# A change to a kernel

A Trainium2 kernel in Tile for eight cores. Each change is traced through the code before it is run; then its result is given, and at the end why.

## The inputs

From the reference program:

~~~python
kernel_name = 'mk_adj_resnorm_d1_adj_r2_11efc2'
_drawn_inputs = setup_float32
def setup_float32(seed: int=0):
    np.random.seed(seed)
    _w = jnp.asarray
    def _rec_inputs():
        import jax
        import jax.numpy as jnp
        _gk = jax.random.key(0)
        x = -0.0005207 + 1.001 * jax.random.normal(jax.random.fold_in(_gk, 1), (4096, 256), jnp.float32)
        _w = (1.0 + jnp.arange(4096, dtype=jnp.float32)) ** (-0.5)
        _w = _w / _w.mean()
        _pij = jnp.clip(0.00195312 * _w[:, None] * _w[None, :], 0.0, 1.0)
        _a = jax.random.uniform(jax.random.fold_in(_gk, 2), (4096, 4096)) < _pij
        _af = _a.astype(jnp.float32)
        adj = _af
        return (x, adj)
    x, adj = _rec_inputs()
    def _L0_gnn_setup():
        import jax, jax.numpy as jnp
        import numpy as np
        N = 2048
        INPUT_DIM = 256
        KEY_DIM = 64
        OUT_DIM = 256
        N_HEADS = 8
        def _xavier_normal(key, shape, gain):
            fan_in, fan_out = (shape[-2], shape[-1])
            std = gain * (2.0 / (fan_in + fan_out)) ** 0.5
            return jax.random.normal(key, shape, dtype=jnp.float32) * std
        key = jax.random.key(0)
        kx, ka, kk, kq, kv, ko = jax.random.split(key, 6)
        gain = 2.0 ** 0.5
        node_matrix = jax.random.normal(kx, (N, INPUT_DIM), dtype=jnp.float32)
        adjacency_matrix = jax.random.randint(ka, (N, N), 0, 2).astype(jnp.float32)
        Wks = _xavier_normal(kk, (N_HEADS, INPUT_DIM, KEY_DIM), gain)
        Wqs = _xavier_normal(kq, (N_HEADS, INPUT_DIM, KEY_DIM), gain)
        Wvs = _xavier_normal(kv, (N_HEADS, INPUT_DIM, KEY_DIM), gain)
        Wo = _xavier_normal(ko, (N_HEADS, KEY_DIM, OUT_DIM), gain)
        return {'node_matrix': node_matrix, 'adjacency_matrix': adjacency_matrix, 'Wks': Wks, 'Wqs': Wqs, 'Wvs': Wvs, 'Wo': Wo}
    _L0_gnn_all = _L0_gnn_setup()
    _L0_gnn_in = {k: v for k, v in _L0_gnn_all.items() if k in ('Wks', 'Wqs', 'Wvs', 'Wo')}
    del _L0_gnn_all
    return {'x': x, 'adj': adj, 'L0_gnn_Wks': _L0_gnn_in['Wks'], 'L0_gnn_Wqs': _L0_gnn_in['Wqs'], 'L0_gnn_Wvs': _L0_gnn_in['Wvs'], 'L0_gnn_Wo': _L0_gnn_in['Wo']}
def setup_float32(seed=0):
    import zlib
    import numpy as np
    out = dict(_drawn_inputs(seed))
    spreads = {}
    factors = {}
    for name, (base, spread) in spreads.items():
        noise = np.random.default_rng([zlib.crc32(name.encode()), seed]).standard_normal(out[name].shape)
        drawn = base * np.exp(spread * noise) if base else spread * noise
        out[name] = jnp.asarray(drawn.astype(out[name].dtype))
    for name, factor in factors.items():
        out[name] = (out[name] * factor).astype(out[name].dtype)
    return out
def setup_inputs():
    return {k: jnp.asarray(v).astype(jnp.bfloat16) for k, v in setup_float32(0).items()}
~~~

## The kernel

This version passes the check below.

~~~python
import ml_dtypes
import numpy as np
import concourse.bass as bass
from concourse import mybir
dt = mybir.dt
ALU = mybir.AluOpType
ACTF = mybir.ActivationFunctionType
AX = mybir.AxisListType
BF, F32, I32, U32 = dt.bfloat16, dt.float32, dt.int32, dt.uint32
BIG = 1.0e16
BLOCKS = ((0, 512, 48), (512, 1024, 40), (1536, 1024, 32), (2560, 1024, 24), (3584, 512, 16))
NCAND = sum(b[2] for b in BLOCKS)
TAKE = (11, 9, 6, 6, 0)
NEAR = (30, 24, 20, 18, 12)
NNEAR = sum(NEAR) - 32
PARTS = ((1, 0, 128), (2, 0, 128), (3, 0, 128), (0, 32, 128), (0, 0, 32))
NREST = NCAND - 32
def input_shard_spec():
    return {}
def groups_of_rows():
    deg = np.minimum(256.0 / np.sqrt(1.0 + 8.0 * np.arange(512)), 256.0) + 1.0
    tot, cnt = np.zeros(32), np.zeros((32, 4), int)
    g, k = np.zeros(512, int), np.zeros(512, int)
    for n in range(512):
        free = [l for l in range(32) if cnt[l, n % 4] < 4]
        l = min(free, key=lambda i: (tot[i] + (16 - cnt[i].sum()) * 5.0, i))
        g[n], k[n] = l, cnt[l].sum()
        cnt[l, n % 4] += 1
        tot[l] += deg[n]
    return g, k
def constants():
    bf = ml_dtypes.bfloat16
    g, k = groups_of_rows()
    n = np.arange(512)
    ind = np.zeros((128, 4, 32), np.float32)
    ind[n % 128, n // 128, g] = 2.0 ** (k + 8)
    p = np.arange(128)
    sel = np.zeros((128, 4, 2, 8, 16), np.float32)
    for t in range(4):
        for lq in range(8):
            for kk in range(16):
                sel[p % 32 == 8 * t + lq, t, kk // 8, lq, kk] = 1
    msk = np.zeros((128, 4, 32), np.float32)
    msk[p, p // 32, :] = 1
    rep = np.zeros((128, 8, 8, 16), np.float32)
    for h in range(8):
        rep[p, p // 16, h, p % 16] = -BIG
    ident = np.eye(128, dtype=np.float32)
    bits = np.zeros((128, NCAND + 33), np.int32)
    o = 0
    om = NCAND + 1
    for (start, _, cap), take in zip(BLOCKS, TAKE):
        bits[:, o : o + cap] = 0x40000000 | start // 512
        bits[:, om : om + take] = start + 8 * (p // 32)[:, None]
        o, om = o + cap, om + take
    bits[:, :NCAND] |= (p // 32 << 3)[:, None]
    bits[:, NCAND] = 1 << (p % 8)
    q = 16 * g + k
    rows = np.zeros((128, 10, 4), np.int32)
    for core in range(8):
        rows[q % 128, core, q // 128] = 8 * n + core
    for i, (t, lo, hi) in enumerate(PARTS):
        here = (q // 128 == t) & (q % 128 >= lo) & (q % 128 < hi)
        rows[q[here] % 128 - lo, 8 + i // 4, i % 4] = n[here]
    iota = np.arange(256).reshape(1, 256).astype(bf)
    places = np.broadcast_to(2.0 ** (np.arange(16, dtype=np.float32) + 8), (128, 16))
    first = np.concatenate([ind.reshape(128, -1).astype(bf), ident.astype(bf), rows.reshape(128, -1).view(bf)], 1)
    rest = np.concatenate([a.reshape(128, -1) for a in (sel, msk, rep, places)], 1).astype(bf)
    return first, rest, bits, iota
def kernel(tc, ins, outs):
    nc = tc.nc
    x, adj = ins["x"], ins["adj"]
    wk, wq, wv, wo = (ins["L0_gnn_" + n] for n in ("Wks", "Wqs", "Wvs", "Wo"))
    out = outs[0]
    c_first, c_rest, c_bits, c_iota = constants()
    d_first = nc.inline_tensor(c_first, name="c_first")
    d_rest = nc.inline_tensor(c_rest, name="c_rest")
    d_bits = nc.inline_tensor(c_bits, name="c_bits")
    d_iota = nc.inline_tensor(c_iota, name="c_iota")
    adj_n = adj[:, :].rearrange("(u p r) m -> r p u m", u=4, r=8)
    out_n = out[:, :].rearrange("(n r) d -> n (r d)", r=8)
    with tc.sbuf_pool(name="per", bufs=1) as per:
        first = per.tile([128, c_first.shape[1]], BF, name="first")
        rest = per.tile([128, c_rest.shape[1]], BF, name="rest")
        bits = per.tile([128, NCAND + 33], I32, name="bits")
        iota = per.tile([1, 256], BF, name="iota")
        nodes_q = per.tile([128, 4], I32, name="nodes_q")
        ones = per.tile([128, 32], BF, name="ones")
        eps = per.tile([128, 1], F32, name="eps")
        A = [per.tile([128, 4, cols], BF, name=f"A{b}") for b, (_, cols, _) in enumerate(BLOCKS)]
        xq = per.tile([128, 4, 256], BF, name="xq")
        GT = per.tile([128, 2, 32, 128], BF, name="GT")
        YT = per.tile([128, 2, 8, 512], BF, name="YT")
        wq_s = per.tile([128, 2, 8, 64], BF, name="wq_s")
        wk_s = per.tile([128, 2, 8, 64], BF, name="wk_s")
        wv_s = per.tile([128, 2, 8, 64], BF, name="wv_s")
        wo_s = per.tile([128, 4, 256], BF, name="wo_s")
        nc.vector.memset(ones[:], 1.0)
        nc.vector.memset(eps[:], 1e-5)
        nc.scalar.dma_start(out=first[:], in_=d_first[:, :])
        nc.scalar.dma_start(out=iota[:], in_=d_iota[:, :])
        pid = nc.partition_id()
        nc.scalar.preload_act_table_set("natural_log_exp_and_others")
        def block(b):
            start, cols, _ = BLOCKS[b]
            return nc.sync.dma_start(out=A[b][:], in_=adj_n[bass.ds(pid, 1), :, :, start : start + cols])
        for b in range(4):
            last = block(b)
        with tc.issue_after(last.ins):
            last = nc.sync.dma_start(out=bits[:], in_=d_bits[:, :])
        def later_loads():
            nc.gpsimd.memset(A[4][0:1, 0, 0:1], 0.0)
            start, cols, _ = BLOCKS[4]
            loads = [(A[4][:], adj_n[bass.ds(pid, 1), :, :, start : start + cols])]
            def weights(w, ws):
                for c in range(2):
                    loads.append((ws[:, c, :, :], w[:, c * 128 : (c + 1) * 128, :].rearrange("h d k -> d h k")))
            weights(wk, wk_s)
            weights(wq, wq_s)
            loads.append((rest[:], d_rest[:, :]))
            weights(wv, wv_s)
            loads.append((wo_s[:], wo[:, :, :].rearrange("(a b) k o -> (b k) a o", b=2)))
            before = last
            for to, of in loads:
                with tc.issue_after(before.ins):
                    before = nc.sync.dma_start(out=to, in_=of)
        ind = first[:, 0:128].rearrange("p (u l) -> p u l", u=4)
        ident = first[:, 128:256]
        rows_i = first[:, 256:336].bitcast(I32).rearrange("p (r t) -> p r t", t=4)
        sel = rest[:, 0:1024].rearrange("p (t h f) -> p t h f", t=4, h=2)
        msk = rest[:, 1024:1152].rearrange("p (s r) -> p s r", s=4)
        rep = rest[:, 1152:2176].rearrange("p (l f) -> p l f", l=8)
        bit = bits[:, NCAND : NCAND + 1]
        rows = first[:, 320:336].bitcast(U32)
        every = [per.tile([hi - lo, 8, 256], BF, name=f"every{i}") for i, (_, lo, hi) in enumerate(PARTS)]
        flags = per.tile([128, 8, 16], BF, name="flags")
        class Tail:
            def __init__(self, i, sb, pp, tag="e", bufs=1):
                t, lo, hi = PARTS[i]
                self.tag, self.bufs = tag, bufs
                self.i, self.t, self.lo, self.n, self.sb, self.pp = i, t, lo, hi - lo, sb, pp
            def heads(self):
                q = 128 * self.t + self.lo
                self.pz = self.pp.tile([128, 4, 128], F32, name="pz", tag=self.tag, bufs=self.bufs)
                for a in range(4):
                    for b in range(2):
                        for c in range(2):
                            nc.tensor.matmul(self.pz[64 * b : 64 * b + 64, a, 0 : self.n], lhsT=wv_s[:, c, 2 * a + b, :], rhs=YT[:, c, 2 * a + b, q : q + self.n], start=c == 0, stop=c == 1)
            def heads_out(self, copy=nc.scalar.copy):
                self.ZT = self.sb.tile([128, 4, 128], BF, name="ZT", bufs=2)
                copy(self.ZT[:, :, 0 : self.n], self.pz[:, :, 0 : self.n])
            def residual(self):
                self.po = self.pp.tile([128, 256], F32, name="po", tag=self.tag, bufs=self.bufs)[0 : self.n, :]
                nc.tensor.matmul(self.po, lhsT=ident[:, self.lo : self.lo + self.n], rhs=xq[:, self.t, :], start=True, stop=False)
            def outputs(self):
                for a in range(4):
                    nc.tensor.matmul(self.po, lhsT=self.ZT[:, a, 0 : self.n], rhs=wo_s[:, a, :], start=False, stop=a == 3)
            def moments(self):
                st = self.sb.tile([128, 6], F32, name="bst", bufs=2)[0 : self.n, :]
                self.mv = self.sb.tile([128, 2], F32, name="mv", bufs=2)[0 : self.n, :]
                nc.vector.bn_stats(out=st, in_=self.po)
                nc.vector.bn_aggr(out=self.mv, in_=st)
            def root(self):
                self.rs = rs = self.sb.tile([128, 2], F32, name="rs", bufs=2)[0 : self.n, :]
                nc.scalar.activation(rs[:, 0:1], self.mv[:, 1:2], ACTF.Ln, bias=eps[0 : self.n, :])
                nc.scalar.activation(rs[:, 1:2], rs[:, 0:1], ACTF.Exp, scale=-0.5)
            def center(self):
                self.ctr = self.sb.tile([128, 256], F32, name="ctr")[0 : self.n, :]
                nc.vector.tensor_scalar(self.ctr, self.po, self.mv[:, 0:1], None, ALU.subtract)
            def scaled(self):
                self.mine = self.sb.tile([128, 256], BF, name="mine", bufs=5)[0 : self.n, :]
                nc.vector.tensor_scalar(self.mine, self.ctr, self.rs[:, 1:2], None, ALU.mult)
            def norm(self):
                self.mine = self.sb.tile([128, 256], BF, name="mine", bufs=5)[0 : self.n, :]
                nc.vector.tensor_scalar(self.mine, self.po, self.mv[:, 0:1], self.rs[:, 1:2], ALU.subtract, ALU.mult)
        def send(t, cc):
            cc.remote_dma_broadcast_einops(every[t.i][:], t.mine, remote_sem=cc.sems[t.i], repeat="R p f -> S p R f")
            cc.wait_inc(cc.sems[t.i], 16, acquire=[every[t.i][:]])
        stores = []
        def store(t):
            one = nc.gpsimd.indirect_dma_start(
                out=out_n, out_offset=bass.IndirectOffsetOnAxis(ap=rows[0 : t.n, t.i : t.i + 1], axis=0), in_=every[t.i][:].rearrange("p r d -> p (r d)"), in_offset=None
            )
            for other in stores:
                tc.declare_no_dep(one.ins, other, reason="the parts hold different rows")
            stores.append(one.ins)
        group = [list(range(8))]
        with tc.sbuf_pool(name="fast", bufs=1) as fs, tc.psum_pool(name="fastp", bufs=2) as pp:
            with tc.collective(replica_groups=group, shared_outs=[flags[:]] + [e[:] for e in every], sems=6) as cc:
                full = attention(tc, x, pid, A, nodes_q, rows_i, xq, GT, YT, wq_s, wk_s, ind, ident, iota, ones, sel, msk, rep, bit, bits, flags, fs, pp, cc, Tail, send, store, later_loads)
        with tc.If(full > 0):
            dense(tc, x, A, GT, YT, ind, rest[:, 2176:2192], ident)
            with tc.sbuf_pool(name="again", bufs=1) as sb, tc.psum_pool(name="againp", bufs=2) as pp:
                parts = [Tail(i, sb, pp) for i in range(len(PARTS))]
                with tc.collective(replica_groups=group, shared_outs=[e[:] for e in every], sems=len(PARTS)) as cc:
                    for t in parts:
                        for stage in (t.heads, t.heads_out, t.residual, t.outputs, t.moments, t.root, t.norm):
                            stage()
                        send(t, cc)
                stores.clear()
                for t in parts:
                    store(t)
def attention(tc, x, pid, A, nodes_q, rows_i, xq, GT, YT, wq_s, wk_s, ind, ident, iota, ones, sel, msk, rep, bit, bits, flags, fs, pp, cc, Tail, send, store, later_loads):
    nc = tc.nc
    ovf = fs.tile([128, 8], F32, name="ovf")
    idxM = fs.tile([128, 3, 32], U32, name="idxM")
    idxS = fs.tile([128, 16], U32, name="idxS")
    B4 = fs.tile([128, 4, 192], BF, name="B4")
    Bh = [fs.tile([128, 128 * m], BF, name=f"Bh{l}") for l, m in enumerate((4, 2))]
    nc.vector.memset(Bh[0][:, 448:512], 1.0)
    nc.vector.memset(Bh[1][:, 128:192], 1.0)
    cand = fs.tile([128, NCAND], F32, name="cand")
    ki = fs.tile([128, NCAND], I32, name="ki")
    km = fs.tile([128, 32], I32, name="km")
    kr = fs.tile([128, NREST], I32, name="kr")
    Ps = [fs.tile([128, 512], BF, name=f"Pp{i}") for i in range(4)]
    for t in Ps:
        nc.vector.memset(t[:, 192:320], 0.0)
    def self_loops(b):
        start, cols, _ = BLOCKS[b]
        for u in range(4):
            lo, hi = max(start, 1024 * u), min(start + cols, 1024 * u + 1024)
            if lo < hi:
                v = A[b][:, u, lo - start : hi - start].rearrange("p (n r) -> p n r", r=8)[:, :, bass.ds(pid, 1)]
                d = slice((lo - 1024 * u) // 8, (hi - 1024 * u) // 8)
                one = nc.vector.tensor_tensor(out=v, in0=v, in1=ident[:, d].unsqueeze(2), op=ALU.max)
        return one
    for b in range(4):
        looped = self_loops(b)
        if b == 1:
            nc.vector.tensor_copy(out=nodes_q[:].unsqueeze(1), in_=rows_i[:, bass.ds(pid, 1), :])
            for t in range(4):
                gathered = nc.gpsimd.indirect_dma_start(out=xq[:, t, :], out_offset=None, in_=x[:, :], in_offset=bass.IndirectOffsetOnAxis(ap=nodes_q[:, t : t + 1].bitcast(U32), axis=0))
            with tc.issue_after(gathered.ins):
                later_loads()
    srcs, keys, offs = [], [], []
    kim = fs.tile([128, 32], I32, name="kim")
    o = om = near = far = 0
    def key(b):
        start, cols, cap = BLOCKS[b]
        n = cols // 4
        pw = pp.tile([128, 256], F32, name="pw", tag="a")
        av = A[b][:].rearrange("p u (a s e) -> p u s e a", s=4, e=8)
        io = iota[:].rearrange("p (e a) -> p e a", e=8)[:, :, 0 : n // 8]
        for s in range(4):
            nc.tensor.matmul(pw[32 * s : 32 * s + 32, 0:n], lhsT=ones[0:1, :], rhs=io, start=True, stop=False, tile_position=(0, 32 * s))
        for u in range(4):
            for s in range(4):
                keyed = nc.tensor.matmul(pw[32 * s : 32 * s + 32, 0:n], lhsT=ind[:, u, :], rhs=av[:, u, s, :, :], start=False, stop=u == 3, tile_position=(0, 32 * s))
        srcs.append(pw[:, 0:n])
        keys.append(fs.tile([128, n], F32, name=f"key{b}"))
        return keyed
    for b in range(4):
        keyed = key(b)
    for b, (_, _, cap) in enumerate(BLOCKS):
        offs.append((o, om, near, far))
        o, om, near, far = o + cap, om + TAKE[b], near + NEAR[b] - TAKE[b], far + cap - NEAR[b]
    def rounds(b, lo, hi):
        o = offs[b][0]
        for r in range(lo, hi):
            m8 = cand[:, o + 8 * r - 8 : o + 8 * r]
            if r:
                nc.vector.match_replace(out=keys[b][:], in_to_replace=m8, in_values=srcs[b], imm_value=-1.0)
                srcs[b] = keys[b][:]
            nc.vector.max(out=cand[:, o + 8 * r : o + 8 * r + 8], in_=srcs[b])
    def take(b, dst, at, lo, hi, copy):
        o = offs[b][0]
        copy(ki[:, o + lo : o + hi], cand[:, o + lo : o + hi])
        nc.vector.scalar_tensor_tensor(dst[:, at : at + hi - lo], ki[:, o + lo : o + hi], 5, bits[:, o + lo : o + hi], ALU.logical_shift_left, ALU.bitwise_or)
    def close(b, copy):
        rounds(b, -(-TAKE[b] // 8), -(-NEAR[b] // 8))
        take(b, kr, offs[b][2], TAKE[b], NEAR[b], copy)
    for b in range(4):
        rounds(b, 0, -(-TAKE[b] // 8))
        o, om = offs[b][0:2]
        (nc.scalar.copy if b < 3 else nc.vector.tensor_copy)(kim[:, om : om + TAKE[b]], cand[:, o : o + TAKE[b]])
        if b < 2:
            close(b, nc.scalar.copy)
    m1 = fs.tile([128, 32], I32, name="m1")
    m2 = fs.tile([128, 32], I32, name="m2")
    nc.vector.tensor_scalar(m1[:], kim[:], 5, 7, ALU.logical_shift_right, ALU.bitwise_and)
    nc.vector.tensor_scalar(m2[:], kim[:], 31, 5, ALU.bitwise_and, ALU.logical_shift_left)
    nc.vector.tensor_tensor(out=m1[:], in0=m1[:], in1=bits[:, NCAND + 1 :], op=ALU.add)
    nc.vector.tensor_tensor(out=m1[:], in0=m1[:], in1=m2[:], op=ALU.add)
    listed = nc.vector.transpose(out=idxM[:, 0, :], in_=m1[:].bitcast(U32))
    with tc.issue_after(looped.ins):
        close(2, nc.vector.tensor_copy)
    with tc.issue_after(listed.ins):
        self_loops(4)
        close(3, nc.vector.tensor_copy)
    with tc.issue_after(keyed.ins):
        key4 = key(4)
    close(4, nc.vector.tensor_copy)
    for b in range(4):
        o, om = offs[b][0:2]
        nc.vector.scalar_tensor_tensor(km[:, om : om + TAKE[b]], kim[:, om : om + TAKE[b]], 5, bits[:, o : o + TAKE[b]], ALU.logical_shift_left, ALU.bitwise_or)
    kn = fs.tile([128, NNEAR], F32, name="kn")
    sq = fs.tile([128, 32], F32, name="sq")
    sp = fs.tile([32, 64], I32, name="sp")
    krf, spf = kr[:].bitcast(F32), sp[:].bitcast(F32)
    src = krf[:, 0:NNEAR]
    for r in range(4):
        nc.vector.max(out=sq[:, 8 * r : 8 * r + 8], in_=src)
        if r < 3:
            nc.vector.match_replace(out=kn[:], in_to_replace=sq[:, 8 * r : 8 * r + 8], in_values=src, imm_value=0.0)
            src = kn[:]
    c3 = fs.tile([32, 4, 24], F32, name="c3")
    for s in range(4):
        nc.vector.tensor_copy(c3[:, s, :], sq[32 * s : 32 * s + 32, 8:32])
    c3v = c3[:].rearrange("p s r -> p (s r)")
    nc.vector.memset(c3v[0:1, :], 0.0)
    for q in range(4):
        nc.vector.max(out=spf[:, 32 + 8 * q : 40 + 8 * q], in_=c3v)
        nc.vector.tensor_copy(spf[:, 8 * q : 8 * q + 8], sq[32 * q : 32 * q + 32, 0:8])
        nc.vector.match_replace(out=c3v, in_to_replace=spf[:, 32 + 8 * q : 40 + 8 * q], in_values=c3v, imm_value=0.0)
    st = fs.tile([32, 2, 32], U32, name="st")
    nodes(nc, fs, sp[:], 32, 64, "s", st[:])
    stv = st[:].rearrange("p a (x y) -> p a x y", y=2)
    for par in range(2):
        for hi in range(2):
            d = 64 * par + 32 * hi
            spilled = nc.vector.tensor_copy(out=idxS[d : d + 32, :], in_=stv[:, hi, :, par])
    def gather(idx, name, bufs):
        t = fs.tile([128, 256], BF, name=name, bufs=bufs)
        nc.gpsimd.indirect_dma_start(out=t[:], out_offset=None, in_=x[:, :], in_offset=bass.IndirectOffsetOnAxis(ap=idx, axis=0))
        return t
    pairs = [4, 5, 6, 7, 8, 9, 10, 11, 12, 13, 14, 15, 1, 2, 3]
    members = {pr: [2 * pr, 2 * pr + 1] for pr in pairs}
    xm, xs = {}, {}
    def main_rows(prs):
        for pr in prs:
            for l in members[pr]:
                xm[l] = gather(idxM[:, 0, l : l + 1], "xm", 30)
    def spill_rows(prs):
        for pr in prs:
            xs[pr] = gather(idxS[:, pr : pr + 1], "xs", 15)
    class Pair:
        def __init__(self, pr):
            self.pr, self.gs = pr, members[pr]
        def gather(self):
            main_rows([self.pr])
            spill_rows([self.pr])
        def rows(self):
            self.pt = pp.tile([128, 2, 3, 128], BF, name="ptx", tag="a")
            for c in range(2):
                for l in self.gs:
                    nc.tensor.transpose(self.pt[:, c, 2 * (l % 2), :], xm[l][:, c * 128 : c * 128 + 128], ident)
                nc.tensor.transpose(self.pt[:, c, 1, :], xs[self.pr][:, c * 128 : c * 128 + 128], ident)
        def rows_out(self, copy=nc.scalar.copy):
            self.XT = fs.tile([128, 2, 3, 128], BF, name="XT", bufs=4)
            copy(self.XT[:], self.pt[:])
        def scores(self):
            XTv = self.XT[:].rearrange("p c b r -> p c (b r)").rearrange("p c (g r) -> p c g r", g=2)
            self.ps = ps = pp.tile([128, 2, 192], F32, name="ps", tag="b")
            for l in self.gs:
                i = l % 2
                nc.tensor.matmul(ps[:, i, :], lhsT=GT[:, 0, l, :], rhs=XTv[:, 0, i, :], start=True, stop=False)
                m, q = (64, 0) if i else (0, 128)
                nc.tensor.matmul(ps[:, i, m : m + 128], lhsT=rep[:, l % 8, :], rhs=B4[:, l // 8, 0:128], start=False, stop=False, skip_group_check=True)
                nc.tensor.matmul(ps[:, i, q : q + 64], lhsT=rep[:, l % 8, :], rhs=B4[:, l // 8, 128:192], start=False, stop=False, skip_group_check=True)
                nc.tensor.matmul(ps[:, i, :], lhsT=GT[:, 1, l, :], rhs=XTv[:, 1, i, :], start=False, stop=True)
        def top(self):
            self.nm = fs.tile([128, 2], F32, name="nm", bufs=4)
            nc.vector.tensor_reduce(out=self.nm[:], in_=self.ps[:], axis=AX.X, op=ALU.max, negate=True)
        def exps(self):
            self.Pw = Ps[self.pr % 4]
            self.P = [self.Pw[:, 0:192], self.Pw[:, 320:512]]
            self.sm = fs.tile([128, 2], F32, name="sm", bufs=4)
            for l in self.gs:
                i = l % 2
                nc.scalar.activation(self.P[i], self.ps[:, i, :], ACTF.Exp, bias=self.nm[:, i : i + 1], accum_out=self.sm[:, i : i + 1])
        def recip(self):
            nc.vector.reciprocal(self.sm[:], self.sm[:])
        def scale(self, copy=nc.vector.tensor_copy):
            P, sm = self.P, self.sm
            for l in self.gs:
                i = l % 2
                if copy == nc.scalar.copy:
                    nc.scalar.mul(P[i], P[i], sm[:, i : i + 1])
                else:
                    nc.vector.tensor_scalar(P[i], P[i], sm[:, i : i + 1], None, ALU.mult)
        def turn(self):
            self.pt = pp.tile([128, 4, 128], BF, name="ptp", tag="c", bufs=1)
            for i in range(4):
                nc.tensor.transpose(self.pt[:, i, :], self.Pw[:, 128 * i : 128 * i + 128], ident)
        def turn_out(self, copy=nc.vector.tensor_copy):
            self.PT = fs.tile([128, 4, 128], BF, name="PT", bufs=3)
            copy(self.PT[:], self.pt[:])
        def sums(self):
            self.py = pp.tile([128, 2, 2, 128], F32, name="py", tag="d", bufs=2)
            for l in self.gs:
                i = l % 2
                for c in range(2):
                    nc.tensor.matmul(self.py[:, i, c, :], lhsT=xm[l][:, c * 128 : c * 128 + 128], rhs=self.PT[:, 3 * i, :], start=True, stop=False)
                    nc.tensor.matmul(self.py[:, i, c, :], lhsT=xs[self.pr][:, c * 128 : c * 128 + 128], rhs=self.PT[:, 1 + i, :], start=False, stop=True)
        def sums_out(self, copy):
            dst = YT[:, :, :, 32 * self.pr + 16 * 0:32 * self.pr + 32].rearrange("p c h (g k) -> p (c h) g k", k=16)
            src = self.py[:].rearrange("p g c (h k) -> p (c h) g k", k=16)
            copy(dst, src)
    class Heavy:
        def __init__(self, l):
            self.l, self.n, self.B, self.XT = l, (4, 2)[l], Bh[l], [None, None]
            self.half = [None, None]
        def gather(self):
            if not self.l:
                spill_rows([0])
            self.xg = [gather(idxM[:, i, self.l : self.l + 1], f"xg{self.l}{i}", 1) for i in range(self.n - 1)] + [xs[0]]
        def rows(self):
            self.pt = pp.tile([128, 2, 4, 128], BF, name="ptx0", tag="a")
            for c in range(2):
                for i in range(self.n):
                    nc.tensor.transpose(self.pt[:, c, i, :], self.xg[i][:, c * 128 : c * 128 + 128], ident)
        def half_rows(self, copy, c):
            self.half[c] = pp.tile([128, 4, 128], BF, name=f"ptx0{c}", tag="a")
            for i in range(self.n):
                nc.tensor.transpose(self.half[c][:, i, :], self.xg[i][:, c * 128 : c * 128 + 128], ident)
        def rows_out(self, copy, c):
            xt = fs.tile([128, 4, 128], BF, name=f"XT{self.l}{c}", bufs=1)
            copy(xt[:, 0 : self.n, :], self.half[c][:, 0 : self.n, :])
            self.XT[c] = xt
        def all_rows_out(self, copy):
            xt = fs.tile([128, 2, 4, 128], BF, name=f"XT{self.l}", bufs=1)
            copy(xt[:, :, 0 : self.n, :], self.pt[:, :, 0 : self.n, :])
            self.XT = [xt[:, 0], xt[:, 1]]
        def scores(self):
            w = 128 * self.n
            self.pw = pp.tile([128, 512], F32, name="ps0", tag="b")
            self.ps = self.pw[:, 0:w]
            for c in range(2):
                nc.tensor.matmul(self.ps, lhsT=GT[:, c, self.l, :], rhs=self.XT[c][:, 0 : self.n, :], start=c == 0, stop=False)
            nc.tensor.matmul(self.ps, lhsT=rep[:, self.l, :], rhs=self.B[:], start=False, stop=True)
        def top(self):
            self.nm = fs.tile([128, 1], F32, name="nm0", bufs=2)
            nc.vector.tensor_reduce(out=self.nm[:], in_=self.ps, axis=AX.X, op=ALU.max, negate=True)
        def exps(self):
            self.sm = fs.tile([128, 1], F32, name="sm0", bufs=2)
            self.Pw = fs.tile([128, 512], BF, name="P0", bufs=2)
            self.P = self.Pw[:, 0 : 128 * self.n]
            nc.scalar.activation(self.P, self.ps, ACTF.Exp, bias=self.nm[:], accum_out=self.sm[:])
        def recip(self):
            nc.vector.reciprocal(self.sm[:], self.sm[:])
        def scale(self, copy):
            if copy == nc.scalar.copy:
                nc.scalar.mul(self.P, self.P, self.sm[:])
            else:
                nc.vector.tensor_scalar(self.P, self.P, self.sm[:], None, ALU.mult)
        def turn(self):
            self.pt = pp.tile([128, 4, 128], BF, name="ptp0", tag="a")
            for i in range(self.n):
                nc.tensor.transpose(self.pt[:, i, :], self.P[:, 128 * i : 128 * i + 128], ident)
        def turn_out(self, copy):
            self.PT = fs.tile([128, 4, 128], BF, name="PT0", bufs=2)
            copy(self.PT[:, 0 : self.n, :], self.pt[:, 0 : self.n, :])
        def sums(self):
            self.py = pp.tile([128, 2, 128], F32, name="py0", tag="d", bufs=2)
            for c in range(2):
                for i in range(self.n):
                    nc.tensor.matmul(self.py[:, c, :], lhsT=self.xg[i][:, c * 128 : c * 128 + 128], rhs=self.PT[:, i, :], start=i == 0, stop=i == self.n - 1)
        def sums_out(self, copy):
            copy(YT[:, :, :, 16 * self.l : 16 * self.l + 16].rearrange("p c h k -> p (c h) k"), self.py[:].rearrange("p c (h k) -> p (c h) k", k=16))
    with tc.issue_after(spilled.ins):
        pb = pp.tile([128, 4, 128], F32, name="pb", tag="c", bufs=1)
        spread(nc, fs, km[:], 128, 32, sel, msk, pb, "m")
        unset(nc, fs, pb[:], bit, B4[:, :, 0:128], [128, 4, 128], "m")
        pb = pp.tile([128, 4, 64], F32, name="pb2", tag="c", bufs=1)
        spread(nc, fs, sp[:], 32, 64, sel, None, pb, "s")
        masked = unset(nc, fs, pb[:], bit, B4[:, :, 128:192], [128, 4, 64], "s")
    wkT = fs.tile([128, 4, 2, 128], BF, name="wkT")
    xqT = fs.tile([128, 2, 512], BF, name="xqT")
    QT = fs.tile([128, 4, 512], BF, name="QT")
    turn = [0]
    def bank(shape, dtype):
        turn[0] += 1
        return pp.tile(shape, dtype, name="pre", tag="bdbde"[turn[0] % 5], bufs=(2, 2, 2, 2, 1)[turn[0] % 5])
    def queries(t):
        pq = bank([128, 4, 128], F32)
        for a in range(4):
            for c in range(2):
                nc.tensor.matmul(pq[:, a, :], lhsT=wq_s[:, c, 2 * a : 2 * a + 2, :].rearrange("p a b -> p (a b)"), rhs=xqT[:, c, 128 * t : 128 * t + 128], start=c == 0, stop=c == 1)
        nc.scalar.mul(QT[:, :, 128 * t : 128 * t + 128], pq[:], 0.125)
    def g_part(t, i, pg):
        c, odd = i // 2, i % 2
        d = 64 * odd
        for j in range(4):
            last = nc.tensor.matmul(pg[:, j, :], lhsT=wkT[d : d + 64, j, c, :], rhs=QT[d : d + 64, j, 128 * t : 128 * t + 128], start=True, stop=True)
        nc.scalar.copy(GT[:, c, 8 * t : 8 * t + 8, :].rearrange("p l (j o k) -> p o j l k", o=2, k=16)[:, odd, :, :, :], pg[:].rearrange("p h (l k) -> p h l k", k=16))
        return last
    def gs(t):
        for i in range(4):
            last = g_part(t, i, bank([128, 4, 128], F32))
        return last
    def g(i):
        g_part((3, 0)[i // 4], i % 4, pp.tile([128, 4, 128], F32, name="pg", tag="e", bufs=1))
    with tc.issue_after(keyed.ins):
        for c in range(2):
            pt = bank([128, 4, 128], BF)
            for a in range(4):
                nc.tensor.transpose(pt[:, a, :], wk_s[:, c, 2 * a : 2 * a + 2, :].rearrange("p a b -> p (a b)"), ident)
            nc.scalar.copy(wkT[:, :, c, :], pt[:])
        for c in range(2):
            pt = bank([128, 4, 128], BF)
            for t in range(4):
                nc.tensor.transpose(pt[:, t, :], xq[:, t, 128 * c : 128 * c + 128], ident)
            nc.scalar.copy(xqT[:, c, :], pt[:].rearrange("p t q -> p (t q)"))
    with tc.issue_after(key4.ins):
        queries(1)
        queries(2)
        gs(1)
        queries(0)
        queries(3)
        gs(2)
        ready = gs(3)
    srt = fs.tile([128, 72], I32, name="srt")
    srtf = srt[:].bitcast(F32)
    flag = fs.tile([128, 16], BF, name="flag")
    kw = fs.tile([128, NREST], F32, name="kw")
    lim = float(np.array([0x40000000 | 1 << 13], np.int32).view(np.float32)[0])
    def lists():
        for r in range(3, 6):
            for b in range(3):
                if -(-NEAR[b] // 8) <= r < BLOCKS[b][2] // 8:
                    rounds(b, r, r + 1)
                    yield
        for b in range(5):
            take(b, kr, NNEAR + offs[b][3], NEAR[b], BLOCKS[b][2], nc.scalar.copy)
        yield
        nc.vector.match_replace(out=kw[:], in_to_replace=sq[:, 0:8], in_values=krf, imm_value=0.0)
        yield
        for r in range(9):
            m8 = srtf[:, 8 * r : 8 * r + 8]
            nc.vector.max(out=m8, in_=kw[:])
            yield
            if r < 8:
                nc.vector.match_replace(out=kw[:], in_to_replace=m8, in_values=kw[:], imm_value=0.0)
                yield
        nodes(nc, fs, srt[:, 0:64], 128, 64, "x", idxM[:, 1:3, :])
        yield
    def masks():
        for l, o in enumerate((384, 192)):
            nc.scalar.copy(Bh[l][:, 0:128], B4[:, 0, 0:128])
            nc.scalar.copy(Bh[l][:, o : o + 64], B4[:, 0, 128:192])
        ws = []
        for i in range(2):
            w = fs.tile([128, 2, 128], BF, name=f"wx{i}")
            wb = fs.tile([128, 2, 32], I32, name=f"wbx{i}")
            ws.append(w)
            for j in range(2):
                nc.vector.tensor_scalar(wb[:, j, :], srt[:, 32 * i : 32 * i + 32], 13 + 8 * j, 255, ALU.logical_shift_right, ALU.bitwise_and)
            yield
            for j in range(2):
                nc.vector.tensor_tensor(out=w[:, j, :].rearrange("p (s r) -> p s r", s=4), in0=wb[:, j, :].unsqueeze(1).to_broadcast([128, 4, 32]), in1=msk, op=ALU.mult)
            yield
        pb = pp.tile([128, 2, 128], F32, name="pb3", tag="c", bufs=1)
        for i in range(2):
            for j in range(2):
                nc.tensor.matmul(pb[:, i, :], lhsT=sel[:, 0, j, :], rhs=ws[i][:, j, :], start=j == 0, stop=j == 1)
        yield
        ua = fs.tile([128, 2, 128], I32, name="uax")
        nc.scalar.copy(ua[:], pb[:])
        yield
        nc.vector.tensor_scalar(ua[:], ua[:], bit, None, ALU.bitwise_and)
        yield
        nc.vector.tensor_scalar(Bh[0][:, 128:384].rearrange("p (a b) -> p a b", a=2), ua[:], 0.0, None, ALU.is_equal)
        yield
    left = fs.tile([128, 4], F32, name="left")
    def overflow():
        nc.vector.memset(ovf[:], 0.0)
        for b in range(4):
            o = offs[b][0] + BLOCKS[b][2]
            nc.vector.tensor_scalar(ovf[:, b : b + 1], cand[:, o - 1 : o], 256.0, None, ALU.is_ge)
            yield
        nc.vector.match_replace(out=keys[4][:], in_to_replace=cand[:, NCAND - 8 :], in_values=keys[4][:], imm_value=-1.0)
        yield
        nc.vector.tensor_reduce(out=left[:, 1:2], in_=krf[:, NNEAR:], axis=AX.X, op=ALU.max)
        nc.vector.tensor_reduce(out=left[:, 0:1], in_=keys[4][:], axis=AX.X, op=ALU.max)
        yield
        nc.vector.match_replace(out=kn[:], in_to_replace=sq[:, 24:32], in_values=kn[:], imm_value=0.0)
        nc.vector.tensor_reduce(out=left[0:32, 3:4], in_=c3v, axis=AX.X, op=ALU.max)
        yield
        nc.vector.tensor_scalar(ovf[:, 4:5], left[:, 0:1], 256.0, None, ALU.is_ge)
        nc.vector.tensor_reduce(out=left[:, 2:3], in_=kn[:], axis=AX.X, op=ALU.max)
        yield
        nc.vector.tensor_scalar(ovf[0:32, 7:8], left[0:32, 3:4], lim, None, ALU.is_ge)
        nc.vector.tensor_tensor(out=left[:, 1:2], in0=left[:, 1:2], in1=left[:, 2:3], op=ALU.max)
        yield
        nc.vector.tensor_scalar(ovf[:, 5:6], srtf[:, 64:65], lim, None, ALU.is_ge)
        nc.vector.tensor_scalar(ovf[:, 6:7], left[:, 1:2], lim, None, ALU.is_ge)
        yield
        nc.vector.memset(flag[:], 0.0)
        for s in range(4):
            nc.vector.memset(ovf[32 * s : 32 * s + 1, 6:7], 0.0)
        yield
        nc.vector.tensor_reduce(out=flag[:, 0:1], in_=ovf[:], axis=AX.X, op=ALU.max)
        yield
    def background():
        yield from lists()
        yield from masks()
        yield from overflow()
    E = mybir.EngineType
    with tc.manual_schedule(engines={E.PE, E.Activation, E.DVE, E.Pool}):
        items = [Pair(pr) for pr in pairs] + [Heavy(0), Heavy(1)]
        parts = [Tail(i, fs, pp) for i in range(3)] + [Tail(3, fs, pp, "b", 2), Tail(4, fs, pp, "a", 2)]
        tails = dict(zip((3, 7, 11, 14, 16), parts))
        n = len(items)
        behind = background()
        def work(count):
            for _ in range(count):
                next(behind, None)
        main_rows(pairs[0:5])
        spill_rows(pairs[0:5])
        ahead = 5
        with tc.issue_after(masked.ins):
            work(3)
        for k in range(-1, 7):
            it = lambda j: items[j] if 0 <= j < n else None
            early = k < 12
            if (j := k + ahead) >= 5 and (a := it(j)):
                a.gather()
            if early and (a := it(k + 1)):
                if k < 0:
                    with tc.issue_after(ready.ins):
                        a.rows()
                else:
                    a.rows()
            if a := it(k):
                a.scores()
            if not early and (a := it(k + 1)):
                a.rows()
            if (t := tails.get(k - 5)):
                t.heads()
            if (t := tails.get(k - 6)):
                t.residual()
                t.outputs()
            if a := it(k - 4):
                a.sums_out(nc.scalar.copy if a.pr % 3 == 0 else nc.vector.tensor_copy)
            if a := it(k):
                a.top()
            if a := it(k - 1):
                a.recip()
            work(1)
            if a := it(k - 1):
                a.scale()
            if a := it(k + 1):
                a.rows_out()
            if a := it(k - 2):
                a.turn()
            if a := it(k - 3):
                a.sums()
            work(1 + (k >= 8))
            if a := it(k):
                a.exps()
            if (t := tails.get(k - 5)):
                t.heads_out()
            if a := it(k - 2):
                a.turn_out()
            if (t := tails.get(k - 7)):
                t.norm()
            if (t := tails.get(k - 6)):
                t.moments()
                t.root()
            work(1 + (k >= 8))
            if 2 <= k < 6:
                g(k + 2)
        for a in items[12:]:
            a.gather()
        stages = dict(T="rows", X="rows_out", S="scores", M="top", E="exps", R="recip", C="scale", U="turn", Q="turn_out", Y="sums", Z="sums_out")
        tail_stages = dict(h="heads", x="residual", o="outputs", z="heads_out", b="moments", r="root", c="center", n="norm")
        order = """
            S7 T8 U5 m1 Z3' Y4 R6 M7 Q5' h1 m2 E7 X8 m3 Y5 Z4 m4 z1' T9 m5 R7 m6 x1 X9' S8 m7 C6 C7' o1 M8 U6 Z5' b1 S9 Q6 E8 T10 g1 m8 M9 U7 Y6 m9 X10 E9 m10 R8
            m11 S10 Q7' C8 R9 Z6' M10 U8 Y7 r1 w1 E10 Q8 T11 C9 Y8 q1 Z7 X11' U9 n1 s1 t1 Q9' S11 w2 R10 h2 w3 C10' Z8 T12 M11 Y9 X12' w4 z2 E11 S12 U10 R11 x2 w5
            C11' M12 T13 E12 o2 X13 w6 Q10' b2 S13 R12 Z9' g2 w7 f C12 U11 M13 Y10 Q11' E13 Z10 T14 U12 X14 Y11 R13 Q12 S14 C13' Z11 r2 M14 U13 q2 Y12 Q13 E14 n2
            s2 t2 Ta15 R14 Tb15 C14' Xa15 h3 Xb15 Z12 T16 S15 X16' z3 U14 M15 Y13 Q14' S16 E15 Z13 Y14 M16 x3 o3 Z14' R15 C15 E16 h4 b3 v1 R16 x4 g3 U15 C16 z4'
            U16 r3 Q15 o4 q3 Q16' n3 Y15 b4 Y16 v2 Z15 x5 Z16' g4 r4 h5 q4 n4 v3 z5' o5 b5 g5 c5 r5 q5 n5 s3 s4 t3 s5 t4 t5
        """
        for word in order.split():
            copy = nc.scalar.copy if word[-1] == "'" else nc.vector.tensor_copy
            a, j = word[0], word[1:].strip("'")
            if word == "f":
                work(100)
                cc.remote_dma_broadcast_einops(flags[:], flag[:], remote_sem=cc.sems[5], repeat="R p f -> S p R f")
                cc.wait_inc(cc.sems[5], 16, acquire=[flags[:]])
            elif word == "v1":
                fr = fs.tile([128, 1], BF, name="fr")
                nc.vector.tensor_reduce(out=fr[:], in_=flags[:, :, 0], axis=AX.X, op=ALU.max)
            elif word == "v2":
                pov = pp.tile([1, 1], F32, name="pov", tag="c", bufs=1)
                nc.tensor.matmul(pov[:], lhsT=fr[:], rhs=ones[:, 0:1], start=True, stop=True)
            elif word == "v3":
                ovi = fs.tile([1, 1], I32, name="ovi")
                nc.vector.tensor_copy(out=ovi[:], in_=pov[:])
            elif a in "mw":
                work(1)
            elif a == "s":
                send(parts[int(j) - 1], cc)
            elif a == "t":
                store(parts[int(j) - 1])
            elif a == "z":
                parts[int(j) - 1].heads_out(copy)
            elif word == "n5":
                parts[4].scaled()
            elif a in tail_stages:
                getattr(parts[int(j) - 1], tail_stages[a])()
            elif j[0] in "ab":
                (items[15].rows_out if a == "X" else items[15].half_rows)(copy, "ab".index(j[0]))
            elif word.startswith("X16"):
                items[16].all_rows_out(copy)
            elif a in "XQZC":
                getattr(items[int(j)], stages[a])(copy)
            elif a in stages:
                getattr(items[int(j)], stages[a])()
    return nc.values_load(ovi[0:1, 0:1], min_val=0, max_val=128)
def nodes(nc, pool, keys, p, n, tag, dst):
    t1 = pool.tile([p, n], I32, name="t1" + tag)
    t2 = pool.tile([p, n], I32, name="t2" + tag)
    t3 = pool.tile([p, n], I32, name="t3" + tag)
    nc.vector.tensor_scalar(t1[:], keys, 7, 9, ALU.bitwise_and, ALU.logical_shift_left)
    nc.vector.tensor_scalar(t2[:], keys, 10, 7, ALU.logical_shift_right, ALU.bitwise_and)
    nc.vector.scalar_tensor_tensor(t3[:], keys, 0x3F8, t2[:], ALU.bitwise_and, ALU.bitwise_or)
    nc.vector.tensor_tensor(out=t1[:], in0=t1[:], in1=t3[:], op=ALU.add)
    nc.vector.transpose(out=dst.rearrange("p a l -> p (a l)"), in_=t1[:].bitcast(U32))
def spread(nc, pool, keys, p, n, sel, msk, dst, tag, ts=(0, 1, 2, 3)):
    wb = pool.tile([p, 2, n], I32, name="wb" + tag, bufs=2)
    nc.vector.tensor_scalar(wb[:, 0, :], keys, 13, 255, ALU.logical_shift_right, ALU.bitwise_and)
    nc.vector.tensor_scalar(wb[:, 1, :], keys, 21, 255, ALU.logical_shift_right, ALU.bitwise_and)
    if msk is None:
        w = pool.tile([p, 2, n], BF, name="w" + tag)
        nc.vector.tensor_copy(out=w[:], in_=wb[:])
    else:
        w = pool.tile([p, 2, 4 * n], BF, name="w" + tag, bufs=2)
        for i in range(2):
            nc.vector.tensor_tensor(
                out=w[:, i, :].rearrange("p (s r) -> p s r", s=4),
                in0=wb[:, i, :].unsqueeze(1).to_broadcast([p, 4, n]),
                in1=msk,
                op=ALU.mult,
            )
    for j, t in enumerate(ts):
        for i in range(2):
            nc.tensor.matmul(dst[:, j, :], lhsT=sel[0:p, t, i, :], rhs=w[:, i, :], start=i == 0, stop=i == 1)
def unset(nc, pool, src, bit, dst, shape, tag):
    a = pool.tile(shape, I32, name="ua" + tag)
    nc.scalar.copy(a[:], src)
    nc.vector.tensor_scalar(a[:], a[:], bit, None, ALU.bitwise_and)
    return nc.vector.tensor_scalar(dst, a[:], 0.0, None, ALU.is_equal)
def dense(tc, x, A, GT, YT, ind, places, ident):
    nc = tc.nc
    with tc.sbuf_pool(name="dn", bufs=1) as dn, tc.psum_pool(name="dnp", bufs=2) as pp:
        X = dn.tile([128, 32, 256], BF, name="X")
        XT = dn.tile([128, 2, 4096], BF, name="dXT")
        nc.sync.dma_start(out=X[:], in_=x[:, :].rearrange("(c p) d -> p c d", p=128))
        perm = dn.tile([128, 4, 512], BF, name="perm")
        nc.vector.tensor_tensor(
            out=perm[:].rearrange("p u (l k) -> p (u l) k", k=16),
            in0=ind.rearrange("p u l -> p (u l)").unsqueeze(2).to_broadcast([128, 128, 16]),
            in1=places.unsqueeze(1).to_broadcast([128, 128, 16]),
            op=ALU.is_equal,
        )
        for a in A:
            nc.vector.tensor_scalar(a[:], a[:], -1.0, None, ALU.add)
        for half in range(2):
            for b in range(8):
                pt = pp.tile([128, 4, 128], BF, name="dpt")
                for i in range(4):
                    nc.tensor.transpose(pt[:, i, :], X[:, 4 * b + i, half * 128 : half * 128 + 128], ident)
                nc.vector.tensor_copy(out=XT[:, half, 512 * b : 512 * b + 512], in_=pt[:].rearrange("p a b -> p (a b)"))
        S = dn.tile([128, 4096], F32, name="dS")
        P = dn.tile([128, 4096], BF, name="dP")
        PT = dn.tile([128, 32, 128], BF, name="dPT")
        R = dn.tile([128, 4, 8, 16], BF, name="dR")
        mx8 = dn.tile([128, 8], F32, name="mx8")
        nm = dn.tile([128, 1], F32, name="dnm")
        sm = dn.tile([128, 1], F32, name="dsm")
        with tc.For_i(0, 32, 1) as l:
            sl = perm[:].rearrange("p u (l k) -> p u l k", k=16)[:, :, bass.ds(l, 1), :]
            for u in range(4):
                nc.vector.tensor_scalar(R[:, u, :, :], sl[:, u, :, :].to_broadcast([128, 8, 16]), BIG, None, ALU.mult)
            for b in range(8):
                a, o = next((A[i], 512 * b - s) for i, (s, w, _) in enumerate(BLOCKS) if s <= 512 * b < s + w)
                ps = pp.tile([128, 512], F32, name="dps")
                for c in range(2):
                    nc.tensor.matmul(ps[:], lhsT=GT[:, c, bass.ds(l, 1), :].rearrange("p a f -> p (a f)"), rhs=XT[:, c, 512 * b : 512 * b + 512], start=c == 0, stop=False)
                for u in range(4):
                    nc.tensor.matmul(ps[:], lhsT=R[:, u, :, :].rearrange("p h k -> p (h k)"), rhs=a[:, u, o : o + 512], start=False, stop=u == 3)
                nc.scalar.copy(S[:, 512 * b : 512 * b + 512], ps[:])
                nc.vector.reduce_max(out=mx8[:, b : b + 1], in_=ps[:], axis=AX.X)
            nc.vector.tensor_reduce(out=nm[:], in_=mx8[:], axis=AX.X, op=ALU.max, negate=True)
            nc.scalar.activation(P[:], S[:], ACTF.Exp, bias=nm[:], accum_out=sm[:])
            nc.vector.reciprocal(sm[:], sm[:])
            nc.vector.tensor_scalar(P[:], P[:], sm[:], None, ALU.mult)
            for b in range(8):
                pt = pp.tile([128, 4, 128], BF, name="dpt")
                for i in range(4):
                    nc.tensor.transpose(pt[:, i, :], P[:, (4 * b + i) * 128 : (4 * b + i + 1) * 128], ident)
                nc.vector.tensor_copy(out=PT[:, 4 * b : 4 * b + 4, :], in_=pt[:])
            py = pp.tile([128, 2, 128], F32, name="dpy")
            for c in range(2):
                for b in range(32):
                    nc.tensor.matmul(py[:, c, :], lhsT=X[:, b, c * 128 : c * 128 + 128], rhs=PT[:, b, :], start=b == 0, stop=b == 31)
            for c in range(2):
                nc.vector.tensor_copy(
                    out=YT[:, c, :, :].rearrange("p h (l k) -> p h l k", k=16)[:, :, bass.ds(l, 1), :],
                    in_=py[:, c, :].rearrange("p (h l k) -> p h l k", l=1, k=16),
                )
~~~

## The check

Each version is built for the chip and then run in the instruction-level simulator with its race detector on. The run must end, and the outputs must be finite and agree with the reference within bounds. A version can fail by a data race, a semaphore race, a deadlock, NaN or inf, wrong values, a read of memory that it has not written, or a refusal by the build. The simulator fills memory that was never written with NaN and refuses most reads of bytes that still belong to an earlier tile. Tile gives a tile its slot at its first write; tiles of one tag take their slots in the order in which the code first writes them, while other ready work may be reordered; a deadlock over slots is found when the kernel is built.

## Change 1, to the kernel above

~~~diff
--- before.py
+++ after.py
@@ -609,8 +609,6 @@
         main_rows(pairs[0:5])
         spill_rows(pairs[0:5])
         ahead = 5
-        with tc.issue_after(masked.ins):
-            work(3)
         for k in range(-1, 7):
             it = lambda j: items[j] if 0 <= j < n else None
             early = k < 12
@@ -637,7 +635,7 @@
                 a.top()
             if a := it(k - 1):
                 a.recip()
-            work(1)
+            work(k > 0)
             if a := it(k - 1):
                 a.scale()
             if a := it(k + 1):
@@ -646,7 +644,7 @@
                 a.turn()
             if a := it(k - 3):
                 a.sums()
-            work(1 + (k >= 8))
+            work(k >= 0)
             if a := it(k):
                 a.exps()
             if (t := tails.get(k - 5)):
@@ -658,7 +656,7 @@
             if (t := tails.get(k - 6)):
                 t.moments()
                 t.root()
-            work(1 + (k >= 8))
+            work(k >= 0)
             if 2 <= k < 6:
                 g(k + 2)
         for a in items[12:]:
@@ -666,7 +664,7 @@
         stages = dict(T="rows", X="rows_out", S="scores", M="top", E="exps", R="recip", C="scale", U="turn", Q="turn_out", Y="sums", Z="sums_out")
         tail_stages = dict(h="heads", x="residual", o="outputs", z="heads_out", b="moments", r="root", c="center", n="norm")
         order = """
-            S7 T8 U5 m1 Z3' Y4 R6 M7 Q5' h1 m2 E7 X8 m3 Y5 Z4 m4 z1' T9 m5 R7 m6 x1 X9' S8 m7 C6 C7' o1 M8 U6 Z5' b1 S9 Q6 E8 T10 g1 m8 M9 U7 Y6 m9 X10 E9 m10 R8
+            l1 l2 S7 l3 l4 T8 l5 l6 l7 l8 l9 l10 U5 m1 Z3' Y4 R6 M7 Q5' h1 m2 E7 X8 m3 Y5 Z4 m4 z1' T9 m5 R7 m6 x1 X9' S8 m7 C6 C7' o1 M8 U6 Z5' b1 S9 Q6 E8 T10 g1 m8 M9 U7 Y6 m9 X10 E9 m10 R8
             m11 S10 Q7' C8 R9 Z6' M10 U8 Y7 r1 w1 E10 Q8 T11 C9 Y8 q1 Z7 X11' U9 n1 s1 t1 Q9' S11 w2 R10 h2 w3 C10' Z8 T12 M11 Y9 X12' w4 z2 E11 S12 U10 R11 x2 w5
             C11' M12 T13 E12 o2 X13 w6 Q10' b2 S13 R12 Z9' g2 w7 f C12 U11 M13 Y10 Q11' E13 Z10 T14 U12 X14 Y11 R13 Q12 S14 C13' Z11 r2 M14 U13 q2 Y12 Q13 E14 n2
             s2 t2 Ta15 R14 Tb15 C14' Xa15 h3 Xb15 Z12 T16 S15 X16' z3 U14 M15 Y13 Q14' S16 E15 Z13 Y14 M16 x3 o3 Z14' R15 C15 E16 h4 b3 v1 R16 x4 g3 U15 C16 z4'
@@ -688,7 +686,7 @@
             elif word == "v3":
                 ovi = fs.tile([1, 1], I32, name="ovi")
                 nc.vector.tensor_copy(out=ovi[:], in_=pov[:])
-            elif a in "mw":
+            elif a in "lmw":
                 work(1)
             elif a == "s":
                 send(parts[int(j) - 1], cc)
~~~

### Trace

1. Hunks in order.
 - Hunk 1: removes `with tc.issue_after(masked.ins): work(3)`, three steps of `background()` on the Vector queue.
 - Hunk 2: `work(1)` after `recip` becomes `work(k > 0)`.
 - Hunk 3: the call after `sums` goes from `work(1 + (k >= 8))` to `work(k >= 0)`.
 - Hunk 4: the same change for the call after `root`.
 - Hunk 5: `order` gains l1 to l10 around S7 and T8.
 - Hunk 6: `"mw"` becomes `"lmw"`, so each l word does `work(1)`.
 - No shape or pool size changes. Only the places where generator steps are emitted move, and with them `cand`, `kr`, `kw`, `srt`, `idxM`, `Bh`, `ovf` and PSUM tag "c".

2. Numbering the generator steps.
 - In `lists()`, ceil(NEAR/8) is 4, 3, 3 and the caps give 6, 5, 4. So r=3 yields for b=1,2, r=4 for b=0,1, and r=5 for b=0: steps 1 to 5.
 - The takes are step 6, and the `match_replace` into `kw` is step 7.
 - The nine-round loop gives 9 maxima and 8 replacements, steps 8 to 24.
 - `nodes(nc, fs, srt[:, 0:64], 128, 64, "x", idxM[:, 1:3, :])` is step 25.
 - `masks()` is steps 26 to 33, with the `pb3` matmuls at 30, the `ua` copy at 31 and `Bh[0]` at 33.
 - `overflow()` is steps 34 to 45.

3. Old count: 3 before the loop, then k=-1..6 is eight trips of three, 24. So 27 steps are emitted when the loop ends. Then m1 to m11 and w1 to w7 add 18, making 45, exactly the whole generator.

4. New count.
 - k=-1: `k > 0` and `k >= 0` are all False, 0 steps.
 - k=0: 0+1+1 = 2 steps.
 - k=3, a middle trip: 3 steps.
 - k=6, the last: 3 steps.
 - The total is 2 + 6·3 = 20. Step 20 is the maximum for r=6, filling `srt[:, 48:56]`. `range(True)` is legal Python, so the booleans themselves cause no fault.

5. Does anything between the loop and l1 need steps 21 to 27? The next lines are `for a in items[12:]: a.gather()`. `items` has 15 pairs followed by `Heavy(0)` and `Heavy(1)`, so these are pairs 1, 2, 3 and both heavies. A pair reads `idxM[:, 0, l : l + 1]` and `idxS`, both written earlier by `listed` and the `idxS` copies. `Heavy(0).gather` has n=4 and runs `gather(idxM[:, i, self.l : self.l + 1], ...)` for i=0, 1, 2, so it reads `idxM[:, 1, 0]` and `idxM[:, 2, 0]`.

6. Who writes `idxM[:, 1:3, :]`? Only the transpose inside `nodes(..., "x", ...)`, step 25. In the old text, 25 is within the 27 steps done before that loop. In the new text, 20 are done, and step 25 falls at l5, after the gathers have been written. Tile derives dependencies from the order in which code accesses a tile. The gather therefore has no earlier writer of those bytes to wait for, and the later transpose only becomes a write that must wait for the read. The tile has a slot through `idxM[:, 0, :]`, yet planes 1 and 2 hold the never-written fill. Read as uint32 row numbers, a NaN pattern is far beyond the 4096 rows of `x`.

7. `Heavy(1)` has n=2, so it reads only `idxM[:, 0, 1]`, which is written. The fault is thus confined to the two extra gathers of `Heavy(0)`.

8. Tag "c", bufs=1: `pb3` is now first written at l10, just before U5, while its reader `ua` comes at m1 after U5. Does this close a cycle? U5 on the Tensor queue waits for `pb3` to be released. That needs the `ua` copy on the Scalar queue, which needs only the `pb3` matmuls issued before U5. Nothing ahead of m1 on that queue needs U5, since Q5' comes later. The preceding `ptp` of item 4 was read by `turn_out` in trip k=6. No cycle shows in the printed order.

9. Does the rest still complete before its use? `Bh[0]` is step 33, reached at m3, and is read by S15, much later. The generator runs out after 20+10+11+7 = 48 calls, and `next(behind, None)` absorbs the surplus. The flag is complete before `f`. Removing the `masked` edge drops an ordering hint on Vector work; data dependencies remain tracked by Tile.

10. Weighing: the only fault found is the `Heavy(0)` gather reading index planes 1 and 2 before any write. It follows from emission order and holds on every schedule. The forecast is a read of unwritten memory, with out-of-range row indices as its sequel.

Verdict before the run: it reads memory that it has not written, or goes out of bounds (chance of passing: 4 in 100).

### Result

The version read memory that it had not written, or went out of bounds.

~~~text
concourse.bass_interp.WorkerFailure: Worker process crashed during simulation: 1 (exit code 1), 2 (exit code 1), 3 (exit code 1), 4 (exit code 1), 5 (exit code 1), 6 (exit code 1), 7 (exit code 1), 8 (exit code 1)
Worker 1 raised RuntimeError: Attempt to read data for sbuf tensor idxM_149 (id: 32) accessed memory that's uninitialized
(The other workers' errors are in this exception's `raised`, and on stderr.)
~~~

## Trying a fix

Step 6 found it. The uninitialized tensor `idxM_149` is `idxM`: `Heavy(0).gather` reads planes 1 and 2 after 20 generator steps, while step 25 writes them. Steps 21 to 25 must come before the gather; only `l1` to `l5` need move, because the remaining deferral is harmless.

~~~diff
--- before.py
+++ after.py
@@ -660,4 +660,5 @@
             if 2 <= k < 6:
                 g(k + 2)
+        work(5)
         for a in items[12:]:
             a.gather()
@@ -665,5 +666,5 @@
         tail_stages = dict(h="heads", x="residual", o="outputs", z="heads_out", b="moments", r="root", c="center", n="norm")
         order = """
-            l1 l2 S7 l3 l4 T8 l5 l6 l7 l8 l9 l10 U5 m1 Z3' Y4 R6 M7 Q5' h1 m2 E7 X8 m3 Y5 Z4 m4 z1' T9 m5 R7 m6 x1 X9' S8 m7 C6 C7' o1 M8 U6 Z5' b1 S9 Q6 E8 T10 g1 m8 M9 U7 Y6 m9 X10 E9 m10 R8
+            S7 T8 l6 l7 l8 l9 l10 U5 m1 Z3' Y4 R6 M7 Q5' h1 m2 E7 X8 m3 Y5 Z4 m4 z1' T9 m5 R7 m6 x1 X9' S8 m7 C6 C7' o1 M8 U6 Z5' b1 S9 Q6 E8 T10 g1 m8 M9 U7 Y6 m9 X10 E9 m10 R8
             m11 S10 Q7' C8 R9 Z6' M10 U8 Y7 r1 w1 E10 Q8 T11 C9 Y8 q1 Z7 X11' U9 n1 s1 t1 Q9' S11 w2 R10 h2 w3 C10' Z8 T12 M11 Y9 X12' w4 z2 E11 S12 U10 R11 x2 w5
             C11' M12 T13 E12 o2 X13 w6 Q10' b2 S13 R12 Z9' g2 w7 f C12 U11 M13 Y10 Q11' E13 Z10 T14 U12 X14 Y11 R13 Q12 S14 C13' Z11 r2 M14 U13 q2 Y12 Q13 E14 n2
~~~

The loop's 20 steps plus `work(5)` reach step 25, so the transpose into planes 1 and 2 precedes the gathers that read them. Steps 21 to 25 are Vector work and S7 and T8 are Tensor work, so the patch keeps each queue's order. Step 30 still falls at `l10`. The remaining risk is the earlier `pb3` in the single slot of tag "c", which the first fault may have hidden; its reader needs nothing from U5, so this risk is small. Chance of passing: 89 in 100.

The patched version passed the check.

The pass confirms that steps 21 to 25 had to precede the gathers; the patched version was not run on a chip. The first fault could not have hidden a slot cycle through `pb3`, as the text before the run allows: a deadlock over slots is found when the kernel is built, and the failing version, with `pb3` already at `l10`, was built and reached the simulator. It cures the fault, as the index planes are now written before they are read. It gives up only the place of `l1` to `l5` in the list. Raising the loop's own counts by five steps would do too, but would undo more.

## Why change 1 failed

Tile orders accesses to a tile by their order in the code, so a reader emitted ahead of the only writer of the bytes it reads has nothing to wait for. Before the change, 3 + 8·3 = 27 generator steps stood ahead of the gathers, and that count alone protected them. On a chip the gathers would take row numbers from whatever SBUF held, so a chip is harmed too (not run).

The trace in hindsight. The forecast was right, by the right cause. Steps 4 to 6 decided it. Step 9 is false in one detail that does not touch the verdict: the generator does not run out after 48 calls, since its 45th and last step falls at `w4` and `w5` to `w7` find nothing left. The same holds in the patched version, where 20 + 5 + 5 + 11 steps stand ahead of `w1`. Step 8 is right that `pb3` before U5 closes no slot cycle: both versions were built with it at `l10`. The NaN-as-row-number sequel in step 6 is an inference that the message neither shows nor needs.

To carry over. When generator calls that emit instructions are thinned or moved, count the steps emitted before each reader outside the generator, and check that every step that writes bytes it reads, here its row numbers, is still among them.
